# A change to a kernel

A Trainium2 kernel in raw Bass. Each change is traced through the code before it is run; then its result is given, and at the end why.

## The inputs

From the reference program:

~~~python
kernel_name = 'mk_flamingo_gated_d1_seqx_r2_4d1db9'
~~~

The reference program's inputs, by name, type and shape:

~~~text
x: float32 [8, 512, 512]
ctx_1024: float32 [8, 512, 512]
g_xattn: float32 [1]
g_ffn: float32 [1]
L0_xattn_Wq: float32 [512, 512]
L0_xattn_bq: float32 [512]
L0_xattn_Wk: float32 [512, 512]
L0_xattn_bk: float32 [512]
L0_xattn_Wv: float32 [512, 512]
L0_xattn_bv: float32 [512]
L0_xattn_Wo: float32 [512, 512]
L0_xattn_bo: float32 [512]
L0_ffn_Wr: float32 [512, 8]
L0_ffn_br: float32 [8]
L0_ffn_W1: float32 [8, 512, 2048]
L0_ffn_b1: float32 [8, 2048]
L0_ffn_W2: float32 [8, 2048, 512]
L0_ffn_b2: float32 [8, 512]
~~~

## The kernel

This version passes the check below. Parts that the changes do not touch are left out, as marked.

~~~python
import math
from contextlib import ExitStack
import concourse.bass as bass
from concourse import mybir
B, S, D = 8, 512, 512
H, HD = 16, 32
E, F = 8, 2048
N = B * S
CAP = math.ceil(1.2 * N / E)
P = 128
KT = D // P
NT = N // P
# ... lines 13 to 18 left out
SX = 16.0
SW = 256.0
SQ = 16.0
SA = 64.0
# ... lines 23 to 29 left out
Y_BANK = (4, 5, 4, 5, 4)
NQ = 8
QK_ORDER = [("q", 0), ("k", 0), ("q", 1), ("k", 1), ("q", 2), ("k", 2), ("q", 3), ("k", 3)]
UNITS = 4 * NG
LAG_B, LAG_C = 6, 7
# ... lines 35 to 40 stand in the diff
GROUP_END = [LAG_C + 4 * g + 3 for g in range(NG)]
RECIP_SLOT = ((11, 12, 13, 14), (15, 16, 16, 17), (19, 19, 20, 20), (23, 23, 23, 23))
GROUP_NORM = [slots[-1] for slots in RECIP_SLOT]
def later_qk(s):
# ... lines 45 to 50 stand in the diff
    def __init__(self):
        self.before, self.per, self.at = [0] * 8, [0] * 8, {}
    def add(self, key, bank):
        self.at[key] = (bank, self.per[bank])
        self.per[bank] += 1
    def close(self, rounds):
        before, per, at = self.before, self.per, self.at
        self.before = [b + rounds * p for b, p in zip(before, per)]
        self.per, self.at = [0] * 8, {}
# ... lines 60 to 63 left out
def layer_kernel(nc, x, ctx_in, g_x, g_f, Wq, bq, Wk, bk, Wv, bv, Wo, bo, Wr, br, W1, b1, W2, b2, out):
# ... lines 65 to 72 left out
    with stack:
# ... lines 74 to 78 left out
        ident = keep("ident", [P, P], f32)
# ... lines 80 to 87 left out
        wT = sb("wT", [P, 4, 2, KT, D], f16)
        bias_rows = sb("bias_rows", [12, P], f32)
        bias = sb("bias", [P, 12], f32)
        tg = sb("tg", [P, 3], f32)
        tgbo = sb("tgbo", [P, D], f32)
# ... lines 93 to 105 left out
        stk = sb("stk", [P, 2, H, S], f16)
# ... lines 107 to 174 left out
        hT = sb("hT", [P, 2, MT, CAP], f16)
        ffn.close()
        banks = Banks()
        RING = (0, 1, 2, 4)
# ... lines 179 to 190 stand in the diff
                banks.add(("qk", i), (2, 4, 0, 1)[i])
            for tt in range(V_FIRST):
                banks.add(("v", tt), (3, 5)[tt])
            for s in range(SLOTS):
                for qt in range(2):
                    if s < UNITS:
                        banks.add(("S", s, qt), qt)
                for i in later_qk(s):
                    banks.add(("qk", i), (2, 4, 2, 4)[i - QK_FIRST])
                if s == X2T_SLOT:
                    for kt in range(KT):
                        banks.add(("x2T", kt), (6, 7, 3, 5)[kt])
                if s == PARTS_SLOT:
                    banks.add("lg_parts", 6)
                for tt in later_v(s):
                    banks.add(("v", tt), (3, 6)[tt - V_FIRST])
                if s == LG_SLOT:
                    banks.add("lg", 7)
                if not last:
                    for i in act_tiles(s):
                        banks.add(("actT", i // KT, i % KT), (1, 0)[i % 2])
                for qt in range(2, KT):
                    if s < UNITS:
                        banks.add(("S", s, qt), qt - 2)
                if 0 <= s - LAG_B < UNITS:
                    for hf in range(2):
                        banks.add(("ST", s - LAG_B, hf), (2, 4)[hf])
            for tt in range(KT):
                banks.add(("o", tt), (2, 4, 0, 1)[tt])
            return banks
        use_loop = batch_banks(False).close(B - 1)
        use_last = batch_banks(True).close(1)
        for kt in range(KT):
            banks.add(("x2T", kt), (2, 0, 1, 4)[kt])
        banks.add("lg_parts", 4)
        banks.add("lg", 4)
        banks.add("b1", 0)
        post = banks.close(1)
# ... lines 229 to 232 left out
        def act_use(key, b):
            return pre(key) if isinstance(b, int) and b == 0 else use_loop(key, b, back=1)
        bank_full = [sem(f"bank_full{i}") for i in range(8)]
        bank_read = [sem(f"bank_read{i}") for i in range(8)]
        def claim(pe, where, key, b=0):
            bank, n = where(key, b)
            if not (isinstance(n, int) and n == 0):
                pe.wait_ge(bank_read[bank], n)
            return psum[:, bank, :], bank_full[bank]
        def filled(eng, where, key, b=0):
            bank, n = where(key, b)
            eng.wait_ge(bank_full[bank], n + 1)
            return psum[:, bank, :], bank_read[bank]
        def read_by_last(where, key, b=0):
            bank, _ = where(key, b)
            return psum[:, bank, :], bank_read[bank]
        def copied(eng, where, key, b=0):
            bank, n = where(key, b)
            eng.wait_ge(bank_read[bank], n + 1)
        settled = sem("settled")
        wr_zero, pick_ready = sem("wr_zero"), sem("pick_ready")
        k_ones = sem("k_ones")
        consts_ready, ident_zero = sem("consts_ready"), sem("ident_zero")
        small_in = sem("small_in")
        w_in = [sem(f"w_in{n}") for n in range(4)]
        w_hi, bias_ready, tanh_done, tgbo_ready = (sem(n) for n in ("w_hi", "bias_ready", "tanh_done", "tgbo_ready"))
# ... lines 259 to 261 left out
        ln_var = [sem("ln1_var"), sem("ln2_var")]
        ln_rstd = [sem("ln1_rstd"), sem("ln2_rstd")]
# ... lines 264 to 294 left out
        def stack_heads(eng, b, i):
# ... lines 296 to 300 left out
            for rows, part in enumerate(ROWS[n]):
                src = qk_rows[n, m, ("hi", "lo").index(part)].rearrange("(j d) s -> d j s", j=4)
                eng.dma_start(stk[32 * rows:32 * rows + 32, n, 4 * m:4 * m + 4, :], src).then_inc(stk_in[m], 16)
# ... lines 304 to 306 left out
        def attention_over(eng):
            copied(eng, post, "lg")
# ... lines 309 to 314 left out
        def _(sp):
            sp.dma_start(xin[:, :, :], x_b[0]).then_inc(x_in, 16)
            raw = [pt[:, 0:2].rearrange("p a b s -> p (a b) s"), pt[:, 2:4].rearrange("p a b s -> p (a b) s"),
                   v32[:, :, :], xres[:, :, :]]
            def weights_in(n):
                sp.dma_start(raw[n], (Wq, Wk, Wv, Wo)[n].rearrange("(t p) d -> p t d", p=P)).then_inc(w_in[n], 16)
            weights_in(0)
            for n, v in enumerate((bq, bk, bv)):
                sp.dma_start(bias_rows[4 * n:4 * n + 4, :], v.rearrange("(t p) -> t p", p=P)).then_inc(small_in, 16)
            sp.dma_start(tgbo[:, :], bo.rearrange("(a d) -> a d", a=1).to_broadcast((P, D))).then_inc(small_in, 16)
            sp.dma_start(tg[:, 0:1], g_x.rearrange("(a d) -> a d", a=1).to_broadcast((P, 1))).then_inc(small_in, 16)
            sp.wait_ge(wr_zero, 1)
            sp.dma_start(wr[:, :, 0:E], Wr.rearrange("(t p) e -> p t e", p=P)).then_inc(small_in, 16)
            weights_in(1)
            sp.dma_start(cin[:, :, :], c_b[0]).then_inc(c_in, 16)
            weights_in(2)
# ... lines 331 to 338 stand in the diff
                    settle(sp)
                    sp.dma_start(out_b[b - 1, tt], xres[:, tt, :]).then_inc(x1_stored, 16)
                for tt in range(KT):
                    sp.wait_ge(x2hl_ready, KT * b + (tt + 1 - KT))
                    settle(sp)
                    sp.dma_start(x2_b[b - 1, tt], x2hl[:, tt, :]).then_inc(x2_stored, 16)
            def batch(b, first, last):
                if not last:
                    sp.wait_ge(act_hi, 2 * KT * b + 2 * KT)
                    settle(sp)
                    sp.dma_start(xin[:, :, :], x_b[b + 1]).then_inc(x_in, 16)
                    sp.dma_start(cin[:, :, :], c_b[b + 1]).then_inc(c_in, 16)
                sp.wait_ge(norm_done, NG * b)
                settle(sp)
                for i in range(QK_FIRST + 2):
                    stack_heads(sp, b, i)
                for g in range(NG):
                    sp.wait_ge(mrow_ready, NG * b + g + 1)
                    rows = stk[96:98, 0, 4 * g:4 * g + 4, :].rearrange("o h (t a q) -> o (h t) a q", t=KT, a=4)
                    for a in range(4):
                        sp.dma_start(rows[:, :, a, :], mrow[32 * a:32 * a + 32, g, :]).then_inc(mrow_in[g], 16)
                    if g == 0:
                        for i in range(QK_FIRST + 2, NQ):
                            stack_heads(sp, b, i)
                    if g == STORE_GROUP:
                        if not first:
# ... lines 365 to 370 stand in the diff
            with sp.Fori(1, B - 1) as b:
                batch(b, False, False)
            batch(B - 1, False, True)
            store_rows(B)
            attention_over(sp)
            sp.dma_start(b1_rows[:, :], b1.rearrange("e (m p) -> (e m) p", p=P)).then_inc(b1_in, 16)
            def chunk(n, i, src, parts):
                if not (isinstance(n, int) and n < 2):
                    sp.wait_ge(chunk_split, 4 * n - 4)
                dst = stage[:, i % 2, :].rearrange("p (k d) -> p k d", k=parts)
                sp.dma_start(dst, src.rearrange("(k p) d -> p k d", p=P)).then_inc(chunk_in[i % 2], 16)
# ... lines 382 to 385 left out
            def expert(e, last):
                for i in range(4):
                    chunk(8 * e + 4 + i, i, W2[e, i * 4 * P:(i + 1) * 4 * P, :], 4)
                    if i == 1:
                        sp.wait_ge(y_biased, C * e)
                        sp.dma_start(b2b[:, :], b2[bass.ds(e, 1), :].to_broadcast((CP, D))).then_inc(b2_in, 16)
# ... lines 392 to 394 left out
            with sp.Fori(1, E - 1) as e:
# ... lines 396 to 398 left out
        def _(pool):
            g = nc.gpsimd
            g.memset(ident[:, :], 0.0).then_inc(ident_zero, 1)
# ... lines 402 to 405 left out
            g.affine_select(out=ident[:, :], in_=ident[:, :], compare_op=ALU.not_equal, fill=1.0, base=0,
# ... lines 407 to 410 left out
            def inverse_deviation(which, tt, n):
                pool.wait_ge(ln_mv[which], n + 1)
                settle(pool)
                g.tensor_scalar(var_eps[:, which, tt:tt + 1], mv[:, which, tt, 1:2], EPS, 1.0 / SX ** 2,
                                ALU.add, ALU.mult).then_inc(ln_var[which], 1)
                pool.wait_ge(ln_var[which], n + 1)
                g.tensor_tensor(rstd[:, which, tt:tt + 1], var_eps[:, which, tt:tt + 1], minus_half[:, :],
# ... lines 418 to 423 stand in the diff
                    if i in (0, 2) and not first:
                        for tt in (i, i + 1):
                            inverse_deviation(1, tt, KT * b + (tt - KT))
                    n = "qk".index(which)
                    if i == QK_FIRST + 2:
                        pool.wait_ge(mrow_ready, NG * b + 1)
                    pool.wait_ge(qk32_ready, NQ * b + i + 1)
                    copied(pool, use, ("qk", i), b)
                    g.tensor_tensor(qks[:, n, 1, m, :], qk32[:, i % 4, :], qks[:, n, 0, m, :],
                                    ALU.subtract).then_inc(qk_split, 1)
                pool.wait_ge(mrow_ready, NG * b + 2)
                if not last:
                    for tt in range(KT):
                        n = KT * b + (KT + tt)
                        inverse_deviation(0, tt, n)
                        pool.wait_ge(ln_rstd[0], n + 1)
                        settle(pool)
                        g.tensor_scalar(xn[:, tt, :], xin[:, tt, :], mv[:, 0, tt, 0:1], rstd[:, 0, tt:tt + 1],
                                        ALU.subtract, ALU.mult).then_inc(xn_ready, 1)
                pool.wait_ge(mrow_ready, NG * b + 3)
                pool.wait_ge(xres_in, 16 * b + 16)
                pool.wait_ge(tgbo_ready, 1)
                for tt in range(KT):
                    g.tensor_tensor(xres[:, tt, :], xres[:, tt, :], tgbo[:, :], ALU.add).then_inc(xres_biased, 1)
                for gr in range(NG):
                    pool.wait_ge(norm_done, NG * b + gr + 1)
                    pool.wait_ge(a_ready, NG * b + gr)
                    settle(pool)
                    g.tensor_scalar(a32[:, :], t32[:, :], SA, bias[:, 8 + gr:9 + gr], ALU.mult, ALU.add).then_inc(a32_ready, 1)
                    pool.wait_ge(a32_ready, NG * b + gr + 1)
                    pool.wait_ge(a_hi, NG * b + gr + 1)
                    g.tensor_tensor(aT[:, 1, gr, :], a32[:, :], aT[:, 0, gr, :], ALU.subtract).then_inc(a_ready, 1)
            batch(0, True, False)
            with pool.Fori(1, B - 1) as b:
                batch(b, False, False)
            batch(B - 1, False, True)
# ... lines 460 to 476 left out
            g.tensor_copy(ident16[:, :], ident[:, :]).then_inc(r_consts, 1)
            pool.wait_ge(r_consts, 17)
            for k, numbers in enumerate((tile_no, row_no)):
# ... lines 480 to 493 left out
            for i in range(4):
                pool.wait_ge(chunk_hi, i + 1)
                pool.wait_ge(stage_scaled, i + 1)
                for q in range(4):
                    cols = slice(q * F // 4, (q + 1) * F // 4)
                    g.tensor_tensor(w1[:, 1, i, cols], stage[:, i % 2, cols], w1[:, 0, i, cols],
                                    ALU.subtract).then_inc(chunk_split, 1)
# ... lines 501 to 508 left out
            step(g.tensor_tensor(r["g"][:, :], r["g"][:, :], r["keep"][:, :], ALU.mult))
            step(g.tensor_scalar(r["g"][:, :], r["g"][:, :], tgf[:, 1:2], None, ALU.mult))
            for k in range(2, VP):
                step(g.tensor_copy(parts[:, :, :, k], gate))
                if k < VP - 1:
                    step(g.tensor_tensor(gate, gate, parts[:, :, :, k], ALU.subtract))
# ... lines 515 to 527 left out
            expert(0, False)
            with pool.Fori(1, E - 1) as e:
                expert(e, False)
            expert(E - 1, True)
            pool.wait_ge(y_added, 16 * C * E)
# ... lines 533 to 556 stand in the diff
                def rows():
                    for kt in range(KT):
                        ps, read = filled(act, where, ("x2T", kt), b)
                        s.activation(x2nT[:, kt, :], ps, ACT.Copy).then_inc(read, 1)
                def parts():
                    ps, read = filled(act, where, "lg_parts", b)
                    s.activation(lg_parts[:, :], ps, ACT.Copy).then_inc(read, 1)
                def logits():
                    ps, read = filled(act, where, "lg", b)
# ... lines 566 to 572 stand in the diff
                    n = "qk".index(which)
                    act.wait_ge(qk_split, NQ * b + max(i - 3, 0))
                    ps, read = filled(act, use, ("qk", i), b)
                    s.activation(qk32[:, i % 4, :], ps, ACT.Identity, scale=SQ / (SX * SW),
                                 bias=bias[:, 4 * n + m:4 * n + m + 1]).then_inc(qk32_ready, 1)
                    s.activation(qks[:, n, 0, m, :], ps, ACT.Identity, scale=SQ / (SX * SW),
                                 bias=bias[:, 4 * n + m:4 * n + m + 1]).then_inc(read, 1)
                def values(tt):
                    ps, read = filled(act, use, ("v", tt), b)
# ... lines 582 to 593 stand in the diff
                        parts()
                    if t < LAG_B:
                        for tt in later_v(t):
                            values(tt)
                    if t == LG_SLOT:
                        logits()
                    u = t - LAG_B
                    for hf in range(2):
                        if 0 <= u < UNITS:
                            act.wait_ge(pv_done, UNITS * b + max(u - 1, 0))
                            bank, _ = use(("ST", u, hf), b)
                            _, read = filled(act, use, ("ST", u, hf), b)
                            s.activation(pt[:, (2 * u + hf) % 4, :, :], psum[:, bank:bank + 2, :], ACT.Exp,
                                         scale=1.0 / (math.sqrt(HD) * SQ * SQ)).then_inc(read, 1)
# ... lines 608 to 610 left out
                    if t in GROUP_END[:-1]:
                        gr = GROUP_END.index(t)
                        act.wait_ge(pv_done, UNITS * b + 4 * gr + 4)
                        act.wait_ge(norm_done, NG * b + max(gr - 1, 0))
                        s.activation(osum[:, gr % 2, :, :], psum[:, 6:8, :], ACT.Copy).then_inc(osum_ready, 1)
                    if t in GROUP_NORM:
                        gr = GROUP_NORM.index(t)
# ... lines 618 to 624 stand in the diff
            rows, parts, logits = router_copy(post, 0, B)
            rows()
            parts()
            logits()
            attention_over(act)
            act.wait_ge(r_in, 32)
            s.activation(tgf[:, 1:2], tgf[:, 0:1], ACT.Tanh).then_inc(r_tanh, 1)
            act.wait_ge(r_step, R_LOGITS)
            s.activation(r["prob"][:, :], r["prob"][:, :], ACT.Exp).then_inc(r_exp, 1)
            ps, read = filled(act, post, "b1")
            s.activation(b1c[:, :, :], ps[:, 0:P].rearrange("p (e m) -> p e m", e=E), ACT.Copy).then_inc(read, 1)
            def split_chunk(n, i, which):
                act.wait_ge(chunk_in[i % 2], 8 * n + 16 - 8 * (i % 2))
                dst = w1[:, 0, i, :] if which == 1 else w2[:, 0, 4 * i:4 * i + 4, :].rearrange("p k d -> p (k d)")
                s.activation(dst, stage[:, i % 2, :], ACT.Copy, scale=SW).then_inc(chunk_hi, 1)
            for i in range(4):
                split_chunk(i, i, 1)
                act.wait_ge(chunk_hi, i + 1)
                s.activation(stage[:, i % 2, :], stage[:, i % 2, :], ACT.Copy, scale=SW).then_inc(stage_scaled, 1)
            copied(act, post, "b1")
            def expert(e, last):
                for m in range(MT):
                    act.wait_ge(h_ready, MT * e + max(m - 3, 0))
                    for ch, (c0, c1) in enumerate(CHUNKS):
                        act.wait_ge(h_full, 2 * MT * e + 2 * m + ch + 1)
                        settle(act)
                        s.activation(h32[:, m % 4, c0:c1], psum[:, (2 * m + ch) % 4, 0:c1 - c0], ACT.Silu,
                                     scale=1.0 / (SX * SW), bias=b1c[:, e, m:m + 1]).then_inc(h_read, 1)
                    act.wait_ge(h_read, 2 * MT * e + 2 * m + 2)
                    s.activation(hT[:, 0, m, :], h32[:, m % 4, :], ACT.Copy).then_inc(h_hi, 1)
# ... lines 655 to 665 left out
        def _(dve):
# ... lines 667 to 669 left out
            v.reduce_sum(pick[:, :], ident[:, :].rearrange("p (k e) -> p e k", e=32)[:, 0:E, :], AX.X).then_inc(pick_ready, 1)
# ... lines 671 to 675 left out
            def normalise(which, tt, n, src, dst, done):
                dve.wait_ge(ln_rstd[which], n + 1)
                v.tensor_scalar(dst, src, mv[:, which, tt, 0:1], rstd[:, which, tt:tt + 1],
                                ALU.subtract, ALU.mult).then_inc(done, 1)
# ... lines 680 to 685 left out
            def inputs_split(b, n, kt):
                if not (isinstance(b, int) and b == 0):
                    ps, _ = filled(dve, act_use, ("actT", n, kt), b)
                    v.tensor_scalar(actT[:, n, 0, kt, :], ps, (1.0, SX)[n], None, ALU.mult).then_inc(act_hi, 1)
                dve.wait_ge(act_hi, 2 * KT * b + (KT * n + kt + 1))
# ... lines 691 to 708 stand in the diff
                            ps, read = filled(dve, use, ("S", t, qt), b)
                            v.reduce_max(mx[:, KT * t + qt:KT * t + qt + 1], ps, AX.X).then_inc(read, 1)
                def reciprocals(g, quarters):
                    if g < NG - 1:
# ... lines 713 to 720 left out
                for t in range(SLOTS + 1):
                    maxima(t, (0, 1))
                    if t % 4 == 0 and 4 <= t <= UNITS:
                        g = t // 4 - 1
                        for qt in (2, 3):
                            copied(dve, use, ("S", 4 * g + 3, qt), b)
                        best = mx[:, 16 * g:16 * g + 16]
                        v.tensor_scalar(mhl[:, g, 0:16], best, -1.0 / SQ ** 2, None, ALU.mult).then_inc(max_hi, 1)
                        dve.wait_ge(max_hi, NG * b + g + 1)
                        v.scalar_tensor_tensor(mhl[:, g, 16:32], best, -1.0 / SQ ** 2, mhl[:, g, 0:16],
                                               ALU.mult, ALU.subtract).then_inc(max_split, 1)
                        dve.wait_ge(max_split, NG * b + g + 1)
# ... lines 733 to 738 stand in the diff
                    for g in range(NG):
                        for quarter in range(4):
                            if t == RECIP_SLOT[g][quarter]:
                                reciprocals(g, (quarter,))
                    if t in GROUP_NORM:
# ... lines 744 to 747 left out
                        v.tensor_tensor(t32[:, :], osum[:, g % 2, 0, :] if g < NG - 1 else psum[:, 6, :], osum[:, g % 2, 1, :],
                                        ALU.mult).then_inc(norm_done, 1)
# ... lines 750 to 756 left out
                for tt in range(KT):
                    ps, read = filled(dve, use, ("o", tt), b)
                    v.scalar_tensor_tensor(xres[:, tt, :], ps, tg[:, 2:3], xres[:, tt, :], ALU.mult, ALU.add).then_inc(read, 1)
                    copied(dve, use, ("o", tt), b)
                    norm_stats(1, tt, KT * b + tt, xres[:, tt, :])
                for tt in range(KT):
                    normalise(1, tt, KT * b + tt, xres[:, tt, :], x2n[:, tt, :], x2n_ready)
                for tt in range(KT):
                    dve.wait_ge(x2n_ready, KT * b + tt + 1)
                    v.tensor_copy(x2hl[:, tt, 0:D], x2n[:, tt, :]).then_inc(x2_hi, 1)
# ... lines 767 to 773 stand in the diff
            attention_over(dve)
            dve.wait_ge(r_in, 32)
            dve.wait_ge(consts_ready, 5)
            steps = [0]
# ... lines 778 to 793 left out
            step(v.scalar_tensor_tensor(prob, logits, 1.0 / SX, each_tile(brb[:, :]), ALU.mult, ALU.add))
            step(v.reduce_max(rs["m1"][:, :], prob, AX.X))
            step(v.tensor_tensor(prob, prob, over_e(rs["m1"][:, :]), ALU.subtract))
            assert steps[0] == R_LOGITS
            v.reduce_sum(group[:, :], ident[:, :].rearrange("p (j r) -> p r j", r=VW), AX.X).then_inc(select_ready, 1)
            dve.wait_ge(select_ready, 1)
            v.scalar_tensor_tensor(select[:, 0:C], group[:, 0:C], float(P), group[:, C:2 * C], ALU.mult, ALU.add).then_inc(select_ready, 1)
# ... lines 801 to 804 left out
            step(v.tensor_tensor(prob, prob, over_e(rs["rz"][:, :]), ALU.mult))
            def highest(src, best, hot_out, first):
                step(v.reduce_max(best, src, AX.X))
                step(v.tensor_tensor(score, src, over_e(best), ALU.is_equal))
                step(v.tensor_tensor(score, score, each_tile(first8[:, :]), ALU.mult))
                step(v.reduce_max(first, score, AX.X))
                step(v.tensor_tensor(hot_out, score, over_e(first), ALU.is_equal))
            highest(prob, rs["p1"][:, :], hot1, rs["s1"][:, :])
            step(v.scalar_tensor_tensor(score, hot1, -4.0, prob, ALU.mult, ALU.add))
# ... lines 814 to 816 left out
            step(v.tensor_tensor(prob, prob, hot1, ALU.mult))
# ... lines 818 to 820 left out
            def find_bits(i, k):
# ... lines 822 to 831 left out
                v.scalar_tensor_tensor(reach[:, :, :], psum[:, 1, 0:3 * E].rearrange("p (k e) -> p k e", e=E), CAP - 0.5,
                                       bit_f[:, :, :], ALU.is_ge, ALU.mult).then_inc(bit_step, 1)
# ... lines 834 to 836 left out
                v.tensor_scalar(bit_f[:, :, :], bit_f[:, :, :], 0.25, None, ALU.mult).then_inc(bit_step, 1)
# ... lines 838 to 854 left out
            step(v.tensor_scalar(room[:, :], psum[:, 1, 0:E], -1.0, float(CAP), ALU.mult, ALU.add))
            def count_before(n):
                dve.wait_ge(r_sum, 2 * n + 2)
                step(v.tensor_tensor_scan(r["inc"][:, :], reset[:, :], psum[:, 3, 0:E * NT], 0.0, ALU.mult, ALU.add))
                step(v.tensor_tensor(r["before"][:, :], r["inc"][:, :], psum[:, 3, 0:E * NT], ALU.subtract))
                step(v.tensor_tensor(r["before"][:, :], r["before"][:, :], psum[:, 2, 0:E * NT], ALU.add))
# ... lines 861 to 864 left out
            step(v.tensor_tensor(keep_m, keep_m, eq, ALU.mult))
# ... lines 866 to 877 left out
            step(v.scalar_tensor_tensor(slot_p[:, :, :], c_of[:, :, :], -float(CP), pos, ALU.mult, ALU.add))
            def take_expert(n):
# ... lines 880 to 885 left out
                v.tensor_tensor(val_e[:, :, 0:VP * C].rearrange("p t (k c) -> p t k c", c=C),
                                mask_e[:, :, :].rearrange("p t (o c) -> p t o c", o=1).to_broadcast((P, NT, VP, C)),
                                parts[:, n, :, :].rearrange("p t (k o) -> p t k o", o=1).to_broadcast((P, NT, VP, C)),
                                ALU.mult).then_inc(val_ready, 1)
# ... lines 890 to 901 left out
            def split_quarter(n, i, q, which):
# ... lines 903 to 906 left out
                v.scalar_tensor_tensor(part[1], stage[:, i % 2, cols], SW, part[0], ALU.mult, ALU.subtract).then_inc(chunk_split, 1)
# ... lines 908 to 921 left out
            def expert(e, more):
                for m in range(MT):
                    dve.wait_ge(h_hi, MT * e + m + 1)
                    v.tensor_tensor(hT[:, 1, m, :], h32[:, m % 4, :], hT[:, 0, m, :], ALU.subtract).then_inc(h_ready, 1)
# ... lines 926 to 944 left out
                for c in range(C):
# ... lines 946 to 954 left out
                    v.scalar_tensor_tensor(y32[:, :], psum[0:CP, Y_BANK[c], :], 1.0 / SW, b2b[:, :],
                                           ALU.mult, ALU.add).then_inc(y_biased, 1)
                    dve.wait_ge(y_biased, C * e + c + 1)
                    v.tensor_scalar(y[:, c, :], y32[:, :], gate_now[:, c:c + 1], None, ALU.mult).then_inc(y_ready, 1)
# ... lines 959 to 964 left out
        def _(pe):
            t_ = nc.tensor
            def product(dst, pairs):
                for i, (lhsT, rhs) in enumerate(pairs):
                    last = t_.matmul(dst, lhsT, rhs, start=(i == 0), stop=(i == len(pairs) - 1))
                return last
            def transposes(dst, srcs):
                for i, src in enumerate(srcs):
                    last = t_.transpose(dst[:, i * P:(i + 1) * P], src, ident[:, :])
# ... lines 974 to 982 stand in the diff
                if kt == 0:
# ... lines 984 to 999 stand in the diff
                    for kt in kts:
                        dst, full = claim(pe, where, ("x2T", kt), b)
                        transposes(dst, [x2n[:, tt, kt * P:(kt + 1) * P] for tt in range(KT)]).then_inc(full, 1)
                def parts():
                    bank_of = [where(("x2T", kt), b)[0] for kt in range(KT)]
                    for kt in (kt for kt in range(KT) if bank_of[kt] not in bank_of[kt + 1:]):
                        copied(pe, where, ("x2T", kt), b)
                    dst, full = claim(pe, where, "lg_parts", b)
                    for kt in range(KT):
                        last = t_.matmul(dst[32 * kt:32 * kt + 32, :], wr[:, kt, :], x2nT[:, kt, :], start=True, stop=True)
                    last.then_inc(full, 1)
                def logits():
                    copied(pe, where, "lg_parts", b)
                    dst, full = claim(pe, where, "lg", b)
                    for tt in range(KT):
                        last = t_.matmul(dst[:, tt * E:(tt + 1) * E], lg_parts[:, tt * P:(tt + 1) * P], pick[:, :],
                                         start=True, stop=True)
                    last.then_inc(full, 1)
                return rows, parts, logits
            def batch(b, last_batch, first=False):
                rows, parts, logits = router(use, b, KT * b)
                def queries_keys(i, halves=range(2)):
                    which, m = QK_ORDER[i]
                    n = "qk".index(which)
                    if m == 0:
                        for kt in range(KT):
                            copied(pe, act_use, ("actT", n, kt), b)
                    if 0 in halves:
                        claim(pe, use, ("qk", i), b)
                    bank, _ = use(("qk", i), b)
                    for kt in [2 * half + j for half in halves for j in range(2)]:
                        for wp, xp in PARTS:
                            last = t_.matmul(psum[:, bank, :], wT[:, n, wp, kt, m * P:(m + 1) * P], actT[:, n, xp, kt, :],
# ... lines 1033 to 1036 left out
                def scores(s, qt):
                    if s < UNITS:
                        dst, full = claim(pe, use, ("S", s, qt), b)
                        t_.matmul(dst, stk[0:96, 0, s, qt * P:(qt + 1) * P], stk[0:96, 1, s, :],
                                  start=True, stop=True).then_inc(full, 1)
                def less_maxima(u, hf):
                    if 0 <= u < UNITS:
                        g, kt = u // 4, u % 4
                        _, full = claim(pe, use, ("ST", u, hf), b)
                        for j in range(2):
                            h = 4 * g + 2 * hf + j
                            last = t_.matmul(psum[:, 2 + 2 * hf + j, :], stk[0:98, 1, h, kt * P:(kt + 1) * P],
                                             stk[0:98, 0, h, :], start=True, stop=True)
                        last.then_inc(full, 1)
                def with_values(u):
                    if 0 <= u < UNITS:
                        g, kt = u // 4, u % 4
                        for j in range(4):
                            h = 4 * g + j
                            t_.matmul(psum[32 * j:32 * j + 32, 6, :], v32[:, kt, HD * h:HD * h + HD],
                                      pt[:, (2 * u + j // 2) % 4, j % 2, :], start=(kt == 0), stop=(kt == KT - 1))
                def with_ones(u):
                    if 0 <= u < UNITS:
                        kt = u % 4
                        for j in range(4):
                            last = t_.matmul(psum[32 * j:32 * j + 32, 7, :], ones32[:, :],
                                             pt[:, (2 * u + j // 2) % 4, j % 2, :], start=(kt == 0), stop=(kt == KT - 1))
                        last.then_inc(pv_done, 1)
                def values(tt, halves=range(2)):
                    if 0 in halves:
                        claim(pe, use, ("v", tt), b)
                    bank, _ = use(("v", tt), b)
                    for kt in [2 * half + j for half in halves for j in range(2)]:
                        for xp, wp in PARTS:
                            last = t_.matmul(psum[:, bank, :], actT[:, 1, xp, kt, tt * P:(tt + 1) * P], wT[:, 2, wp, kt, :],
# ... lines 1072 to 1075 left out
                def filling(s, half):
# ... lines 1077 to 1079 left out
                        rows((2 * half, 2 * half + 1))
                    if (s, half) == (PARTS_SLOT, 1):
                        parts()
                    for tt in later_v(s):
                        values(tt, (half,))
# ... lines 1085 to 1091 stand in the diff
                    pe.wait_ge(k_ones, 1)
                for s in range(SLOTS):
                    if s % 4 == 0 and s < UNITS:
                        pe.wait_ge(stk_in[s // 4], 96 * b + 96)
                    scores(s, 0)
# ... lines 1097 to 1099 left out
                    if u == 0:
                        copied(pe, use, ("v", 2), b)
                        copied(pe, use, ("x2T", 3), b)
# ... lines 1103 to 1105 left out
                    if not last_batch and s > UNITS:
                        for i in act_tiles(s):
                            inputs_transposed(b + 1, i // KT, i % KT)
                    if 0 <= s - LAG_C < UNITS:
                        v_ = s - LAG_C
                        if v_ < KT:
                            copied(pe, use, ("v", v_), b)
                        if v_ % 4 == 0:
                            if v_ == 0:
                                pe.wait_ge(norm_done, NG * b)
                                copied(pe, use, ("v", 3), b)
                                copied(pe, use, "lg", b)
                            else:
                                pe.wait_ge(osum_ready, (NG - 1) * b + v_ // 4)
                        for hf in range(2):
                            copied(pe, use, ("ST", v_, hf), b)
                    with_values(s - LAG_C)
                    if not last_batch and s == UNITS:
                        for i in act_tiles(s):
                            inputs_transposed(b + 1, i // KT, i % KT)
                    scores(s, 2)
                    less_maxima(u, 1)
# ... lines 1128 to 1133 stand in the diff
                            claim(pe, use, ("o", tt), b)
                        bank, _ = use(("o", tt), b)
                        for kt in gs:
                            if tt == 0:
                                pe.wait_ge(a_ready, NG * b + kt + 1)
                            for ap, wp in PARTS:
                                last = t_.matmul(psum[:, bank, :], aT[:, ap, kt, tt * P:(tt + 1) * P], wT[:, 3, wp, kt, :],
# ... lines 1141 to 1144 left out
            batch(0, False, True)
            with pe.Fori(1, B - 1) as b:
                batch(b, False)
            batch(B - 1, True)
# ... lines 1149 to 1153 left out
            dst, full = claim(pe, post, "b1")
            t_.transpose(dst[:, 0:P], b1_rows[:, :], ident[:, :]).then_inc(full, 1)
            pe.wait_ge(r_consts, R_CONSTS)
            def sum_counts(i, k, counts, n):
                pe.wait_ge(cnt_ready, UNROLL * i + (k + 1))
                t_.matmul(psum[:, 1, 0:n], ones[:, :], counts[:, :], start=True, stop=True).then_inc(cnt_summed, 1)
# ... lines 1160 to 1163 left out
            for marks, n in (("eq", R_EQ), ("keep", R_KEEP)):
                pe.wait_ge(r_step, n)
                t_.matmul(psum[:, 2, 0:E * NT], tri[:, :], r[marks][:, :], start=True, stop=True).then_inc(r_sum, 1)
                t_.matmul(psum[:, 3, 0:E * NT], ones[:, :], r[marks][:, :], start=True, stop=True).then_inc(r_sum, 1)
            def table(n):
# ... lines 1169 to 1171 left out
                for t in range(NT):
# ... lines 1173 to 1175 left out
                    mm = t_.matmul(psum[32 * j:32 * j + 32, 5, 0:CP], val_e[:, t, :], hot[:, t, :],
                                   start=(t < 4), stop=(t >= NT - 4))
                mm.then_inc(tab_summed, 1)
            def select_slots(n):
                pe.wait_ge(tab_copied, n + 1)
                t_.matmul(psum[0:CP, 5, 256:256 + 2 * C], by_tile[:, :], select[:, :], start=True, stop=True).then_inc(tab_full, 1)
            def rows_in(n, i):
# ... lines 1183 to 1186 left out
                for c in range(C):
                    col = (i % 2) * D + (i // 2) * P
                    last = t_.transpose(bank16(6 + i % 2)[:, c, :], xg[:, c, col:col + P], ident16[0:CP, 0:CP])
# ... lines 1190 to 1195 left out
            def expert(e, last):
                for m in range(MT):
# ... lines 1198 to 1204 left out
                    for kt in range(KT):
                        if m == 0:
                            pe.wait_ge(chunk_split, 4 * (8 * e + kt + 1))
                        for wp, xp in PARTS:
                            for ch, (c0, c1) in enumerate(CHUNKS):
                                mm = t_.matmul(psum[:, (2 * m + ch) % 4, 0:c1 - c0], w1[:, wp, kt, m * P:(m + 1) * P],
# ... lines 1211 to 1268 left out
~~~

## The check

Each version is built for the chip and then run in the instruction-level simulator with its race detector on. The run must end, and the outputs must be finite and agree with the reference within bounds. A version can fail by a data race, a semaphore race, a deadlock, NaN or inf, wrong values, a read of memory that it has not written, or a refusal by the build. The simulator fills memory that was never written with NaN and refuses most reads of bytes that still belong to an earlier tile. The race detector takes semaphore waits and drains, with what follows from them, as order. Queue order serves between TensorE's matmuls and transposes, except in the row-tile case below; on another engine it does not order a compute instruction's write after an earlier compute instruction's read, whatever the distance. It also counts as data races, when nothing orders them, two engines on one PSUM bank and 32-partition quadrant, reads included; two matmuls from different row tiles of one tiling mode into one bank and quadrant; and two Pool instructions in which different Q7 cores both read or both write the same 16 partitions, the cores being counted from each operand's start partition. A wait on an engine's compute instruction covers its earlier compute instructions. Most reads of SBUF or PSUM bytes last written under another tensor's name are refused, padding included.

## Change 1, to the kernel above

~~~diff
--- before.py
+++ after.py
@@ -35,6 +35,8 @@
 SLOTS = UNITS + LAG_C
 LN_SLOT = 1
 QK_FIRST, QK_SLOT = 4, (0, 1, 3, 4)
+WV_AFTER = 2
+WO_SLOT = (0, 0, 1, 1)
 V_FIRST, V_SLOT = 2, (5, 6)
 X2T_SLOT, PARTS_SLOT, LG_SLOT = 2, 4, 5
 STORE_GROUP = 1
@@ -45,6 +47,8 @@
     return [QK_FIRST + j for j, slot in enumerate(QK_SLOT) if slot == s]
 def later_v(s):
     return [V_FIRST + j for j, slot in enumerate(V_SLOT) if slot == s]
+def wo_tiles(s):
+    return [kt for kt, slot in enumerate(WO_SLOT) if slot == s]
 def act_tiles(s):
     return [i for i in range(2 * KT) if min(UNITS + i, SLOTS - 1) == s]
 class Banks:
@@ -179,12 +183,15 @@
         def act_banks(n):
             for kt in range(KT):
                 banks.add(("actT", n, kt), RING[kt])
-        banks.add("bias", 6)
-        for n in range(4):
+        for n in range(2):
             for kt in range(KT):
                 banks.add(("w", n, kt), RING[kt])
-            if n < 2:
-                act_banks(n)
+        banks.add("bias", 6)
+        for n in range(2):
+            act_banks(n)
+        for n, ring in ((2, (6, 7, 3, 5)), (3, (6, 7, 6, 7))):
+            for kt in range(KT):
+                banks.add(("w", n, kt), ring[kt])
         pre = banks.close(1)
         def batch_banks(last):
             for i in range(QK_FIRST):
@@ -331,8 +338,6 @@
             weights_in(3)
             sp.dma_start(brb[:, :], br.rearrange("(a e) -> a e", a=1).to_broadcast((P, E))).then_inc(r_in, 16)
             sp.dma_start(tgf[:, 0:1], g_f.rearrange("(a e) -> a e", a=1).to_broadcast((P, 1))).then_inc(r_in, 16)
-            for kt in range(KT):
-                copied(sp, pre, ("w", 3, kt))
             def store_rows(b):
                 for tt in range(KT):
                     copied(sp, use_before, ("o", tt), b)
@@ -365,6 +370,9 @@
                             store_rows(b)
                             sp.wait_ge(x1_stored, 16 * KT * b)
                             sp.wait_ge(x2n_ready, KT * b)
+                        else:
+                            for kt in range(KT):
+                                copied(sp, pre, ("w", 3, kt))
                         settle(sp)
                         sp.dma_start(xres[:, :, :], x_b[b]).then_inc(xres_in, 16)
             batch(0, True, False)
@@ -418,6 +426,9 @@
                                 ALU.pow).then_inc(ln_rstd[which], 1)
             for tt in range(KT):
                 inverse_deviation(0, tt, tt)
+            pool.wait_ge(ln_rstd[0], KT)
+            g.memset(stk[96:98, 1, :, :], SQ * SQ).then_inc(k_ones, 1)
+            pool.wait_ge(k_ones, 1)
             def batch(b, first, last):
                 heads_stacked(pool, b)
                 for i, (which, m) in enumerate(QK_ORDER):
@@ -533,24 +544,29 @@
         @block.scalar
         def _(act):
             s = nc.scalar
-            act.wait_ge(small_in, 96)
-            s.activation(tg[:, 1:2], tg[:, 0:1], ACT.Tanh).then_inc(tanh_done, 1)
-            act.wait_ge(tanh_done, 1)
-            s.activation(tg[:, 2:3], tg[:, 1:2], ACT.Copy, scale=1.0 / (SA * SW)).then_inc(tgbo_ready, 1)
-            s.activation(tgbo[:, :], tgbo[:, :], ACT.Copy, scale=tg[:, 1:2]).then_inc(tgbo_ready, 1)
-            ps, read = filled(act, pre, "bias")
-            s.activation(bias[:, 0:8], ps[:, 0:8], ACT.Copy, scale=SQ).then_inc(bias_ready, 1)
-            s.activation(bias[:, 8:12], ps[:, 8:12], ACT.Copy, scale=SA).then_inc(read, 1)
             def inputs_hi(n, kt):
                 ps, _ = filled(act, pre, ("actT", n, kt))
                 s.activation(actT[:, n, 0, kt, :], ps, ACT.Copy, scale=(1.0, SX)[n]).then_inc(act_hi, 1)
-            for n in range(4):
+            def weights_hi(n, kt):
+                ps, _ = filled(act, pre, ("w", n, kt))
+                s.activation(wT[:, n, 0, kt, :], ps, ACT.Copy, scale=SW).then_inc(w_hi, 1)
+            def small_inputs():
+                act.wait_ge(small_in, 96)
+                s.activation(tg[:, 1:2], tg[:, 0:1], ACT.Tanh).then_inc(tanh_done, 1)
+                act.wait_ge(tanh_done, 1)
+                s.activation(tg[:, 2:3], tg[:, 1:2], ACT.Copy, scale=1.0 / (SA * SW)).then_inc(tgbo_ready, 1)
+                s.activation(tgbo[:, :], tgbo[:, :], ACT.Copy, scale=tg[:, 1:2]).then_inc(tgbo_ready, 1)
+                ps, read = filled(act, pre, "bias")
+                s.activation(bias[:, 0:8], ps[:, 0:8], ACT.Copy, scale=SQ).then_inc(bias_ready, 1)
+                s.activation(bias[:, 8:12], ps[:, 8:12], ACT.Copy, scale=SA).then_inc(read, 1)
+            for n in range(2):
                 for kt in range(KT):
-                    ps, _ = filled(act, pre, ("w", n, kt))
-                    s.activation(wT[:, n, 0, kt, :], ps, ACT.Copy, scale=SW).then_inc(w_hi, 1)
-                if n < 2:
-                    for kt in range(KT):
-                        inputs_hi(n, kt)
+                    weights_hi(n, kt)
+            for n in range(2):
+                for kt in range(KT):
+                    inputs_hi(n, kt)
+                if n == 0:
+                    small_inputs()
             act.wait_ge(bias_ready, 1)
             copied(act, pre, "bias")
             def router_copy(where, b, slot):
@@ -566,7 +582,7 @@
                     settle(act)
                     s.activation(lg[:, slot, :], ps[:, 0:KT * E], ACT.Copy).then_inc(read, 1)
                 return rows, parts, logits
-            def batch(b, last):
+            def batch(b, last, first=False):
                 rows, parts, logits = router_copy(use, b, b)
                 def queries_keys(i):
                     which, m = QK_ORDER[i]
@@ -582,12 +598,18 @@
                     s.activation(v32[:, tt, :], ps, ACT.Copy, scale=1.0 / (SX * SW)).then_inc(read, 1)
                 heads_stacked(act, b)
                 for i in range(QK_FIRST):
+                    if first and i == WV_AFTER:
+                        for kt in range(KT):
+                            weights_hi(2, kt)
                     queries_keys(i)
                 for tt in range(V_FIRST):
                     values(tt)
                 for t in range(SLOTS + 1):
                     for i in later_qk(t):
                         queries_keys(i)
+                    if first:
+                        for kt in wo_tiles(t):
+                            weights_hi(3, kt)
                     if t == X2T_SLOT:
                         rows()
                     if t == PARTS_SLOT:
@@ -618,7 +640,7 @@
                         act.wait_ge(norm_done, NG * b + gr + 1)
                         s.activation(aT[:, 0, gr, :], t32[:, :], ACT.Identity, scale=SA,
                                      bias=bias[:, 8 + gr:9 + gr]).then_inc(a_hi, 1)
-            batch(0, False)
+            batch(0, False, True)
             with act.Fori(1, B - 1) as b:
                 batch(b, False)
             batch(B - 1, True)
@@ -691,18 +713,21 @@
                 ps, read = read_by_last(act_use, ("actT", n, kt), b)
                 v.scalar_tensor_tensor(actT[:, n, 1, kt, :], ps, (1.0, SX)[n], actT[:, n, 0, kt, :],
                                        ALU.mult, ALU.subtract).then_inc(read, 1)
-            for n in range(4):
+            def weights_split(n, kt):
+                dve.wait_ge(w_hi, KT * n + kt + 1)
+                ps, read = read_by_last(pre, ("w", n, kt))
+                v.scalar_tensor_tensor(wT[:, n, 1, kt, :], ps, SW, wT[:, n, 0, kt, :],
+                                       ALU.mult, ALU.subtract).then_inc(read, 1)
+            for n in range(2):
                 for kt in range(KT):
-                    dve.wait_ge(w_hi, KT * n + kt + 1)
-                    ps, read = read_by_last(pre, ("w", n, kt))
-                    v.scalar_tensor_tensor(wT[:, n, 1, kt, :], ps, SW, wT[:, n, 0, kt, :],
-                                           ALU.mult, ALU.subtract).then_inc(read, 1)
-                if n < 2:
-                    for kt in range(KT):
-                        inputs_split(0, n, kt)
+                    weights_split(n, kt)
+            for n in range(2):
+                for kt in range(KT):
+                    inputs_split(0, n, kt)
             dve.wait_ge(tgbo_ready, 2)
-            v.memset(stk[96:98, 1, :, :], SQ * SQ).then_inc(k_ones, 1)
-            def batch(b, last):
+            for kt in range(KT):
+                weights_split(2, kt)
+            def batch(b, last, first=False):
                 def maxima(t, qts):
                     if t < UNITS:
                         for qt in qts:
@@ -733,6 +758,9 @@
                         dve.wait_ge(mrow_in[g], 64 * b)
                         v.transpose(mrow[:, g, :], mhl[:, g, :]).then_inc(mrow_ready, 1)
                     maxima(t, (2, 3))
+                    if first:
+                        for kt in wo_tiles(t):
+                            weights_split(3, kt)
                     if not last:
                         for i in act_tiles(t):
                             inputs_split(b + 1, i // KT, i % KT)
@@ -767,7 +795,7 @@
                     dve.wait_ge(x2_hi, KT * b + tt + 1)
                     v.tensor_tensor(x2hl[:, tt, D:2 * D], x2n[:, tt, :], x2hl[:, tt, 0:D],
                                     ALU.subtract).then_inc(x2hl_ready, 1)
-            batch(0, False)
+            batch(0, False, True)
             with dve.Fori(1, B - 1) as b:
                 batch(b, False)
             batch(B - 1, True)
@@ -974,9 +1002,6 @@
                 return last
             pe.wait_ge(consts_ready, 4)
             pe.wait_ge(pick_ready, 1)
-            pe.wait_ge(small_in, 96)
-            dst, full = claim(pe, pre, "bias")
-            t_.transpose(dst[:, 0:12], bias_rows[:, :], ident[0:12, 0:12]).then_inc(full, 1)
             raw = [pt[:, 0:2].rearrange("p a b s -> p (a b) s"), pt[:, 2:4].rearrange("p a b s -> p (a b) s"),
                    v32[:, :, :], xres[:, :, :]]
             def inputs_transposed(b, n, kt):
@@ -984,16 +1009,23 @@
                     pe.wait_ge(*((xn_ready, KT * b + KT), (c_in, 16 * b + 16))[n])
                 dst, full = claim(pe, act_use, ("actT", n, kt), b)
                 transposes(dst, [(xn, cin)[n][:, tt, kt * P:(kt + 1) * P] for tt in range(KT)]).then_inc(full, 1)
-            for n in range(4):
-                pe.wait_ge(w_in[n], 16)
+            def weights_transposed(n, kt):
+                if kt == 0:
+                    pe.wait_ge(w_in[n], 16)
+                dst, full = claim(pe, pre, ("w", n, kt))
+                transposes(dst, [raw[n][:, m, kt * P:(kt + 1) * P] for m in range(KT)]).then_inc(full, 1)
+            def weights_copied(n):
                 for kt in range(KT):
-                    dst, full = claim(pe, pre, ("w", n, kt))
-                    transposes(dst, [raw[n][:, m, kt * P:(kt + 1) * P] for m in range(KT)]).then_inc(full, 1)
-                if n < 2:
-                    for kt in range(KT):
-                        inputs_transposed(0, n, kt)
-            for kt in range(KT):
-                copied(pe, pre, ("w", 3, kt))
+                    copied(pe, pre, ("w", n, kt))
+            for n in range(2):
+                for kt in range(KT):
+                    weights_transposed(n, kt)
+            pe.wait_ge(small_in, 96)
+            dst, full = claim(pe, pre, "bias")
+            t_.transpose(dst[:, 0:12], bias_rows[:, :], ident[0:12, 0:12]).then_inc(full, 1)
+            for n in range(2):
+                for kt in range(KT):
+                    inputs_transposed(0, n, kt)
             def router(where, b, n):
                 def rows(kts=range(KT)):
                     pe.wait_ge(x2n_ready, n)
@@ -1085,7 +1117,14 @@
                     if (s, half) == (LG_SLOT, 1):
                         logits()
                 for i in range(QK_FIRST):
+                    if first and i < 2:
+                        weights_copied(i)
+                    if first and i == WV_AFTER:
+                        for kt in range(KT):
+                            weights_transposed(2, kt)
                     queries_keys(i)
+                if first:
+                    weights_copied(2)
                 for tt in range(V_FIRST):
                     values(tt)
                 if first:
@@ -1128,6 +1167,11 @@
                     scores(s, 3)
                     with_ones(s - LAG_C)
                     filling(s, 1)
+                    if first:
+                        for kt in wo_tiles(s):
+                            weights_transposed(3, kt)
+                if first:
+                    weights_copied(3)
                 for gs in (range(KT - 1), range(KT - 1, KT)):
                     for tt in range(KT):
                         if gs[0] == 0:
~~~

### Trace

1. Hunks in order.
- Constants: `WV_AFTER = 2`, `WO_SLOT = (0, 0, 1, 1)`, and the helper `wo_tiles`.
- Bank plan: w0 and w1 on RING (0,1,2,4), then bias on 6, act0 and act1 on RING, w2 on 6,7,3,5, w3 on 6,7,6,7.
- SP: the wait on the w3 copies moves from the prologue to just before batch 0's `xres` load.
- Pool: takes over the memset of `stk[96:98, 1]` and the `k_ones` increment.
- ACT: prologue order becomes w0, w1, act0, small inputs, act1; w2 goes before query/key tile 2; w3 goes into slots 0 and 1.
- DVE: w0, w1, act0, act1, the `tgbo_ready` wait, w2, then w3 in slots 0 and 1; its memset goes.
- PE: w0, w1, bias, act0, act1; w2 before tile 2; w3 at the ends of slots 0 and 1; the single wait on w3 becomes `weights_copied(0..3)`.

2. Does the bank numbering match PE issue order?
- Bank 0: w0k0, w1k0, act0k0, act1k0 are n=0..3. PE issues them in that order; banks 1, 2 and 4 are alike.
- Bank 6: bias 0, w2k0 1, w3k0 2, w3k2 3. PE issues bias in the prologue, w2 before tile 2, w3k0 in slot 0 and w3k2 in slot 1.
- Bank 7: w2k1 0, w3k1 1, w3k3 2. Banks 3 and 5 hold one w2 tile each.
- The batch uses that follow are v0 and v1 on 3 and 5 after tile 3, and x2T on 6,7,3,5 in slot 2. These come after w3's slots 0 and 1, so `before` = 4,4,4,1,4,1,4,3 agrees with execution.

3. Can a claim be met too soon on bank 6, where both ACT and DVE increment `bank_read`? ACT's second bias copy makes 1. The claim of w2k0 waits for 1, and DVE's split makes 2. w3k0 waits for 2 and its split makes 3; w3k2 waits for 3 and its split makes 4; x2T waits for 4 before ACT can add a fifth. Each threshold has one increment that can reach it, because the next fill waits for it. SP's waits of 3 and 4 on bank 6, and 2 and 3 on bank 7, have the same property.

4. Do ACT and DVE meet in one bank? `weights_hi` reads after `filled`; `weights_split` has `dve.wait_ge(w_hi, KT * n + kt + 1)`. ACT issues n=0,1,2,3 in order, so 9..12 name w2 and 13..16 name w3. While DVE reads bank 6, ACT may read bank 7, which is another bank. Slot 0 and 1 neighbours are S on 0/1 and qk4, qk5 on 2/4. The Trainium skill's PSUM page makes bank and quadrant the unit of collision, and no pair shares one unordered.

5. Is there a wait cycle in batch 0's prologue?
- PE: `weights_copied(0)`, tile 0, `weights_copied(1)`, tile 1, w2, tiles 2 and 3, `weights_copied(2)`, values.
- ACT: tiles 0 and 1, w2, tiles 2 and 3, values.
- DVE reaches w2 once `tgbo_ready` is 2. That comes from `small_inputs`, which needs act0 filled and the bias transpose; PE issues bias before act0, and ACT's position asks for nothing later. `small_in` 96 depends on SP DMAs behind `wr_zero`, whose setter is left out and unchanged.
- DVE's w2 split needs ACT after tiles 0 and 1, which need DVE's act splits, already done. No cycle appears.

6. Slots 0 and 1.
- PE in slot 0 needs S(0,0..1) read by DVE for S(0,2..3). DVE does `maxima(0, (0,1))` and `maxima(0, (2,3))` before its w3 split.
- ACT at t=0 handles qk4 (the printed order puts `later_qk` first; PE's call lies partly in left-out lines of `filling`, before the w3 block), then w3k0 and w3k1, which PE fills at the slot's end.
- ACT's qk4 asks `qk_split` for 1, and Pool can supply tiles 0..5 before it stops at i=6 for `mrow_ready`.
- PE's slot 1 needs DVE's slot 1 maxima, after DVE's w3 tiles 0 and 1, after ACT's slot 0, after PE's slot 0. The dependence always runs backwards. Slot 1 repeats it; in slots 2 and up `wo_tiles` is empty.
- The loop batches call with `first=False`.

7. Are raw weights overwritten before PE reads them?
- Raw w0 and w1 sit in `pt`, first rewritten by Exp at slot 6, after ACT itself waited on their fills.
- Raw w2 sits in `v32`, which ACT rewrites in `values(0)`; ACT has waited on all four w2 fills.
- Raw w3 sits in `xres`, rewritten by SP at g=1 after `copied(sp, pre, ("w", 3, kt))`, covering PE through ACT and DVE. That wait is in the `else` of `if not first`, and `batch(0, True, False)` takes it. Pool's bias add waits on `xres_in`, and DVE's use follows. Closed.

8. What else did SP's removed prologue wait protect? Next on SP in batch 0 is `act_hi` 8, then loads of `xin` and `cin`. `act_hi` 8 means ACT read all eight fills, so PE finished with `xn` and `cin`, and `xn` came from `xin`. The `stk` DMAs write rows 0..95, and `mrow` writes rows 96..97 of half 0. No byte depends on the lost wait.

9. What did PE's removed wait on w3 protect? `wT` n=0, 1, 2 and 3 each have their own `weights_copied` before the first matmul that reads them: tile 0, tile 1, values, outputs. DVE's split waits for ACT's hi part, so its increment covers both halves. `actT` is covered by `copied(pe, act_use, ...)` at m=0. Where `x2n` gets its first content in batch 0 is left out; DVE instructions before w0's split stay covered by `weights_copied(0)`.

10. Is the Pool memset ordered and legal? It writes fp16 SBUF at partition 96 with 256.0. The GPSIMD page warns that consecutive Pool instructions are no barrier between Q7 cores; `pool.wait_ge(ln_rstd[0], KT)` stands before it and `pool.wait_ge(k_ones, 1)` after, so neither neighbour can overlap. Reader: PE waits `k_ones` 1 before its slots, and `less_maxima` reads these rows from slot 6 on. DVE's increment is gone, so the count still has one source.

11. Small operands: ACT reads `bias` in tile 0 after `bias_ready` 1 and `copied(act, pre, "bias")`. Pool reads `bias` and `tgbo` after waits on later ACT tiles. DVE waits `tgbo_ready` 2 before any use of `tg`.

12. No fault was found. The riskiest new access is the overwrite of `xres` while it still serves as raw Wo; SP's `copied(sp, pre, ("w", 3, kt))` closes it. What remains open lies in left-out lines of `filling` and the setup. The forecast is a pass.

Verdict before the run: it passes the check (chance of passing: 88 in 100).

### Result

The version passed the check. It also gave the right result on a Trainium2 chip.

## Why change 1 passed

A near version failed with a data race:

~~~text
RaceCondition: Serialization hazard (Pool instruction with Q7 core 6 writing SBUF partitions 96-111 then Pool instruction with Q7 core 0 writing SBUF partitions 96-111): the earlier instruction is Pool instruction #19 and engine Pool is only synchronized with Pool instructions through #18 when the current instruction issues; two Q7 cores both reading, or both writing, the same 16 SBUF partitions at the same time can corrupt data and hang the Pool engine (seen on trn2 hardware). Make the Pool engine wait for the earlier instruction's completion before it issues the current one.
Earlier instruction:
[cut]
~~~

From that version to this one:

~~~diff
--- before.py
+++ after.py
@@ -427,5 +427,7 @@
             for tt in range(KT):
                 inverse_deviation(0, tt, tt)
+            pool.wait_ge(ln_rstd[0], KT)
             g.memset(stk[96:98, 1, :, :], SQ * SQ).then_inc(k_ones, 1)
+            pool.wait_ge(k_ones, 1)
             def batch(b, first, last):
                 heads_stacked(pool, b)
~~~

The easiest place to break is the memset that Change 1 moves from DVE to Pool: `g.memset(stk[96:98, 1, :, :], SQ * SQ)`. Its operand starts at partition 96. The rule comes from the check and the message: in a Pool compute instruction the Q7 cores are counted from the operand's start partition, and two cores must not both write the same 16 partitions while unordered. So core 0 serves the memset, while core 6 serves partitions 96-111 of an instruction that starts at 0.

The near version lacked both new waits. Its message names #19 (core 6 writing 96-111) and then core 0 writing there, with Pool synchronized only through #18. #19 is likely the last `rstd` `tensor_tensor` of `inverse_deviation`: the wait on `ln_var` inside it covers only the `tensor_scalar` before.

`pool.wait_ge(ln_rstd[0], KT)` waits for that last increment, the fourth. `pool.wait_ge(k_ones, 1)` does the same for the Pool instruction after the memset, likely the first `qks` subtraction. A version with only one of the two waits was not run. In the earlier passing kernel the memset ran on DVE, where no Q7 cores are involved. The GPSIMD page likewise says consecutive Pool instructions are no barrier between cores.

The trace in hindsight. The forecast was right. One sentence of step 2 is false, without effect: v0 and v1 are issued after tile 3 and before slot 0, so they do not come after w3's slots. Their banks 3 and 5 hold no w3 tile, so the numbering still agrees. Step 10 decided it: it quoted the waits on both sides of the memset and closed the overlap with either neighbour. It did not work out which cores meet on partitions 96-111; the near version's message supplies core 6 and core 0. Step 12 named the `xres` overwrite as the riskiest access; that one was sound too, by SP's `copied(sp, pre, ("w", 3, kt))`. Steps 5, 6, 8 and 9 rested partly on left-out lines (the setter of `wr_zero`, the start of `filling`, `ROWS`, the setup of `x2n`), and step 10 on the left-out definition of `u`. The pass settles those doubts for the simulator; the chip run gave the right result as well.

To carry over. When a memset or other compute instruction on a partition slice that does not start at 0 moves to Pool, count the Q7 cores from that start and look for a completion wait on each side, before it and before the next Pool instruction on the same partitions.
